# A change to a kernel

A Trainium2 kernel in raw Bass for eight cores. Each change is traced through the code before it is run; then its result is given, and at the end why.

## The inputs

From the reference program:

~~~python
kernel_name = 'mk_metaformer_d1_conv_nchw256_r2_6f81c8'
~~~

The reference program's inputs, by name, type and shape, before any split over the cores:

~~~text
x: float32 [4, 128, 32, 256]
L0_conv_Wq: float32 [256, 256]
L0_conv_bq: float32 [256]
L0_conv_Wk: float32 [256, 256]
L0_conv_W1: float32 [16, 128]
L0_conv_W2: float32 [128, 16]
L0_ffn_Wr: float32 [128, 8]
L0_ffn_br: float32 [8]
L0_ffn_W1: float32 [8, 128, 128]
L0_ffn_b1: float32 [8, 128]
L0_ffn_g1: float32 [8, 128]
L0_ffn_be1: float32 [8, 128]
L0_ffn_m1: float32 [8, 128]
L0_ffn_v1: float32 [8, 128]
L0_ffn_W2: float32 [8, 128, 128]
L0_ffn_b2: float32 [8, 128]
L0_ffn_g2: float32 [8, 128]
L0_ffn_be2: float32 [8, 128]
L0_ffn_m2: float32 [8, 128]
L0_ffn_v2: float32 [8, 128]
L0_ffn_Wo: float32 [8, 128, 128]
L0_ffn_bo: float32 [8, 128]
~~~

## The kernel

This version passes the check below. Parts that the changes do not touch are left out, as marked.

~~~python
from contextlib import ExitStack
import numpy as np
import concourse.bass as bass
from concourse import mybir
F32 = mybir.dt.float32
F32R = mybir.dt.float32r
ALU = mybir.AluOpType
ACT = mybir.ActivationFunctionType
AX_X = mybir.AxisListType.X
CORES = 8
P = 128
B, C, T, F = 4, 128, 32, 256
HEADS = 8
HD = F // HEADS
R = 16
E = 8
FH = F // P
TL = P // HD
TQ = T // TL
N = T * HD
BANK = 512
HALVES = N // BANK
PAIR = 2
CPB = TQ // PAIR
NCH = B * CPB
TPC = HEADS * PAIR
RING = 4
UNITS = B * E * HALVES
UPB = E * HALVES
WHOLE = UPB // 2
STORE = 32
OUT_SLOTS = 4
SPLIT_LAG = 6
LEAD = 5
LN_C_EPS = 1e-6
LN_T_EPS = 1e-5
BN_EPS = 1e-3
SCALE = float(HD) ** -0.5
LN_EXP_TABLES = "natural_log_exp_and_others"
CONST_COLS = (P, HD, P)
CONST_AT = np.cumsum((0,) + CONST_COLS).tolist()
STATS_PARTS = 4
VECTOR_STEPS = ("prm_var", "centre_weights", "stats", "var", "centre", "k_copy", "top", "gate_sum", "se_relu", "gate", "x1",
                "norm_t", "xn_low", "logits_add", "low1", "route_shift", "route_share")
POOL_STEPS = ("params", "fold", "low_weights", "pick", "xn_first")
SCALAR_STEPS = ("prm_root", "high_weights", "root", "q_copy", "exp", "se_exp", "attn_T_copy", "root_t", "x1_copy", "xn_rest",
                "xn_copy", "relu1", "relu2", "route_exp", "route_copy")
TENSOR_STEPS = ("prepare", "sum", "proj", "scores", "key_rows", "se1", "se2", "attn_T", "values", "x1_T", "xn_T", "logits",
                "layer1", "layer2", "route_T")
PLAN = {
# ... lines 51 to 107 left out
    "layer2": (31, 37, 44, 51, 55, 58, 62, 65, 67, 73, 77, 80, 85, 89, 92, 94, 98, 101, 104, 106, 108, 111, 115, 119,
        122, 124, 126, 130, 132, 135, 137, 138),
    "route_T": (129,),
}
def in_order(steps):
    return [(s, i) for _, s, i in sorted((place, s, i) for s in steps for i, place in enumerate(PLAN[s]) if place is not None)]
def rest_steps():
    steps, weighed, added, n = [], 0, 0, UNITS - STORE
    def add(upto, seconds):
        nonlocal weighed, added
        while added < min(upto, seconds if seconds == UNITS else seconds - SPLIT_LAG):
            while weighed < min(added + 1 + LEAD, seconds):
                steps.append(("weigh", weighed))
                weighed += 1
            steps.append((3, added))
            added += 1
    add(1, STORE)
    for i in range(n):
        u = STORE + i
        goal = 1 + (UNITS - 1) * (i + 1) // n
        if u + 1 < UNITS:
            steps.append((1, u + 1))
        add(added + (goal - added) // 2, u)
        steps.append((2, u))
        add(goal, u)
    add(UNITS, UNITS)
    return steps
REST = rest_steps()
def build_program(bacc):
    nc = bacc.Bacc("TRN2", target_bir_lowering=False, num_devices=CORES)
    def dram(name, shape, kind="ExternalInput"):
        return nc.dram_tensor(name, shape, F32, kind=kind)
    x_pos = dram("x_pos", [NCH, P, HEADS * C * PAIR]).ap()
    x_own_in = dram("x_own_in", [P, B, TQ, C]).ap()
# ... lines 142 to 156 left out
    with ctx:
        def sem(name):
            return ctx.enter_context(nc.semaphore(name))
        def scope():
            s = ExitStack()
            def sb(name, shape, dt=F32):
                return s.enter_context(nc.sbuf_tensor(name, shape, dt))
            return s, sb
        whole, sb = scope()
# ... lines 166 to 170 left out
        w_hi = [sb(f"w{n}_hi", [P, E, P], F32R) for n in range(2)]
        w_lo = [sb(f"w{n}_lo", [P, E, P], F32R) for n in range(2)]
# ... lines 173 to 177 left out
        b2_col = sb("b2_col", [P, E])
        bo = sb("bo_sb", [E, C])
        ps = ctx.enter_context(nc.psum_tensor("ps", [P, 8, BANK], F32))
        s_p, sb = scope()
# ... lines 182 to 187 left out
        s_h, sb = scope()
        ctx.enter_context(s_h)
        h2 = [sb(f"h2_{i}", [P, BANK]) for i in reversed(range(STORE))][::-1]
        s_a, sb = scope()
# ... lines 192 to 236 left out
        wr = sb("wr_sb", [C, E])
        wr_centred = sb("wr_centred", [C, E])
        s_a.close()
        s_d, sb = scope()
        h2_hi = sb("h2_hi", [P, OUT_SLOTS, BANK], F32R)
        h2_lo = sb("h2_lo", [P, OUT_SLOTS, BANK], F32R)
        wo_raw = sb("wo_raw", [P, E, P])
        w_hi.append(sb("wo_hi", [P, E, P], F32R))
        w_lo.append(sb("wo_lo", [P, E, P], F32R))
        route_T = sb("route_T", [E, N])
        w_buf = sb("w_buf", [P, E, N])
        bo_sum = sb("bo_sum", [C, N])
        s_d.close()
# ... lines 250 to 252 left out
        def bank1(u):
            return (1, 7)[u % 2]
        def bank2(u):
            return 2 if u < STORE or u % 2 == 0 else 0
        def before(bank, u):
            return max((v for v in range(u) if bank(v) == bank(u)), default=-1)
        def acc(b, j):
            return ps[:, 3 + 2 * (b % 2) + j]
        def tile(i):
            return tok_ps[:, i // 4, (i % 4) * C:(i % 4 + 1) * C]
        def logits_ps(b):
            bank = tok_ps[:, 0] if b < B - 1 else ps[:, 0]
            return bank[:, 0:TQ * E].rearrange("p (i e) -> p i e", e=E)
        def head(h):
            return att_ps[:, h // 4, (h % 4) * C:(h % 4 + 1) * C]
        def place(u):
            return u // UPB, u % UPB // HALVES, u % HALVES
        def columns(j):
            return slice(j * BANK, (j + 1) * BANK)
        def weighed_by_pool(u):
            return u % 2 == 1
        x_loaded = [sem(f"x_loaded{i}") for i in range(RING)]
        small_loaded = sem("small_loaded")
        consts_loaded = sem("consts_loaded")
        prm_loaded = sem("prm_loaded")
        w_loaded = [sem(f"w_loaded{n}") for n in range(3)]
        chan_loaded = [sem(f"chan_loaded{b}") for b in range(B)]
# ... lines 280 to 294 left out
        xm_ready = sem("xm_ready")
# ... lines 296 to 331 left out
        route_T_loaded = sem("route_T_loaded")
        route_loaded = [sem(f"route_loaded{e}") for e in range(E)]
# ... lines 334 to 343 left out
        w_lo_ready = sem("w_lo_ready")
        z1_full = sem("z1_full")
        h1_ready = sem("h1_ready")
        h1_hi_ready = sem("h1_hi_ready")
        h1_lo_ready = sem("h1_lo_ready")
        z2_full = sem("z2_full")
        h2_ready = sem("h2_ready")
        weighed_dve = sem("weighed_dve")
        weighed_pool = sem("weighed_pool")
        h2_hi_ready = sem("h2_hi_ready")
        h2_lo_ready = sem("h2_lo_ready")
        acc_added = sem("acc_added")
        bo_loaded = sem("bo_loaded")
        bo_sum_full = sem("bo_sum_full")
        bo_sum_ready = sem("bo_sum_ready")
        bo_added = sem("bo_added")
        out_ready = sem("out_ready")
        out_stored = sem("out_stored")
        K_FIRST = HEADS // FH // 2
        Q_COPIES = FH + HEADS // FH - K_FIRST
        XN_FIRST = TQ // 2
        SMALL = 6
        W1, W2, WO = range(3)
        BO_AT = 10
        def chunk_view(k):
            return ring[:, k % RING].rearrange("p (h c j) -> p h c j", h=HEADS, j=PAIR)
        def wait(eng, signal, value):
            if value > 0:
                eng.wait_ge(signal, value)
        def newton_step(eng, link, v, y, t, out_, signal):
            link(eng.tensor_tensor(t, v, y, ALU.mult))
            link(eng.tensor_tensor(t, t, y, ALU.mult))
            link(eng.tensor_scalar(t, t, -0.5, 1.5, ALU.mult, ALU.add))
            eng.tensor_tensor(out_, y, t, ALU.mult).then_inc(signal, 1)
        def wait_read1(eng, u):
            if 0 <= u < WHOLE:
                eng.wait_ge(h1_ready, u + 1)
            elif u >= WHOLE:
                eng.wait_ge(h1_lo_ready, u - WHOLE + 1)
        def weighed(u):
            return (weighed_pool, u // 2 + 1) if weighed_by_pool(u) else (weighed_dve, u // 2 + 1)
        def weigh(eng, u, signal):
            b, e, j = place(u)
            eng.wait_ge(route_loaded[e], 16)
            eng.wait_ge(h2_ready, u + 1)
            eng.tensor_tensor(h2[u % STORE][:], h2[u % STORE][:], w_buf[:, e, columns(j)], ALU.mult).then_inc(signal, 1)
        with nc.Block() as block:
            @block.sync
            def _(sp):
                def load_chunk(k):
                    if k >= RING:
                        sp.wait_ge(chunk_used, k - RING + 1)
                    sp.dma_start(ring[:, k % RING], x_pos[k]).then_inc(x_loaded[k % RING], 16)
                def load_own(b):
                    wait(sp, x1_pos_ready, HALVES * (b - 1))
                    sp.dma_start(x_own[:, b % 2], x_own_in[:, b]).then_inc(own_loaded[b], 16)
                    sp.dma_start(x1[:, b], x_chan[:, b]).then_inc(chan_loaded[b], 16)
                load_chunk(0)
                sp.dma_start(consts[:], consts_in).then_inc(consts_loaded, 16)
                load_chunk(1)
                sp.dma_start(prm[:, 0:5], prm_in).then_inc(prm_loaded, 16)
                load_chunk(2)
                load_chunk(3)
                sp.dma_start(wqk[:], wqk_in).then_inc(small_loaded, 16)
                sp.dma_start(bq_col[:], bq_in).then_inc(small_loaded, 16)
                sp.dma_start(se1_T[:], se1_in).then_inc(small_loaded, 16)
                sp.dma_start(se2_T[:], se2_in).then_inc(small_loaded, 16)
                sp.dma_start(br_bc[:], br_in.to_broadcast([P, E])).then_inc(small_loaded, 16)
                sp.dma_start(wr[:], wr_in).then_inc(small_loaded, 16)
                sp.dma_start(w_raw[W1][:], w_ins[W1]).then_inc(w_loaded[W1], 16)
                load_own(0)
                for k in range(RING, NCH):
                    load_chunk(k)
                    if k == 4:
                        sp.dma_start(w_raw[W2][:], w_ins[W2]).then_inc(w_loaded[W2], 16)
                    if k == 5:
                        sp.wait_ge(prm_ready, 1)
                        sp.dma_start(bn_rows[0:2].rearrange("n (e u) -> (n e) u", e=E), prm[:, 5]).then_inc(bn_stored, 16)
                        sp.dma_start(bn_rows[2].rearrange("(e u) -> e u", e=E), prm[0:E, 7]).then_inc(bn_stored, 16)
                    if k == 6:
                        sp.wait_ge(bn_stored, 32)
                        for i, row in enumerate((0, 2, 1)):
                            sp.dma_start(bn_bc[:, i].rearrange("p e u -> p (e u)"),
                                         bn_rows[row].unsqueeze(0).to_broadcast([P, E * P])).then_inc(bn_bc_loaded[i], 16)
                    if k == 9:
                        load_own(1)
                    if k == 14:
                        load_own(2)
                load_own(3)
                sp.wait_ge(chunk_used, NCH)
                sp.dma_start(wo_raw[:], w_ins[WO]).then_inc(w_loaded[WO], 16)
                sp.dma_start(bo[:], bo_in).then_inc(bo_loaded, 16)
                sp.wait_ge(route_T_copied, 1)
                sp.dma_start(route_rows.rearrange("e (i p) -> i e p", p=P),
                             route_rows_sb[:]).then_inc(route_stored, 16)
                sp.wait_ge(route_stored, 16)
                sp.dma_start(w_buf[:, 0], route_rows[0].unsqueeze(0).to_broadcast([P, N])).then_inc(route_loaded[0], 16)
                sp.dma_start(route_T[:], route_rows[:]).then_inc(route_T_loaded, 16)
                for e in range(1, E):
                    sp.dma_start(w_buf[:, e], route_rows[e].unsqueeze(0).to_broadcast([P, N])).then_inc(route_loaded[e], 16)
                for b in range(B):
                    for j in range(HALVES):
                        sp.wait_ge(out_ready, HALVES * b + j + 1)
                        sp.dma_start(out[:, b, columns(j)], x1[:, b, columns(j)]).then_inc(out_stored, 16)
                sp.wait_ge(out_stored, 16 * HALVES * B)
            @block.gpsimd
            def _(pool):
                chained = [0]
                def link(op):
                    chained[0] += 1
                    op.then_inc(pool_chain, 1)
                    pool.wait_ge(pool_chain, chained[0])
                def picks(k):
                    b, q = divmod(k, CPB)
                    own = rstd[:, b, q].rearrange("p h j -> p (h j)")
                    pool.wait_ge(guess_ready, k + 1)
                    newton_step(pool, link, var[:, k % 2], guess[:, k % 2], newton[:], own, rstd_ready)
                    pool.wait_ge(rstd_ready, k + 1)
                    wait(pool, chunk_used, k - 1)
                    pool.tensor_tensor(pick[:, k % 2].rearrange("p h j f -> p (h j) f"),
                                       own.unsqueeze(2).to_broadcast([P, TPC, HD]),
                                       column_of.unsqueeze(1).to_broadcast([P, TPC, HD]), ALU.mult).then_inc(pick_ready, 1)
                b_, g_, m_, v_, be_, scale_, shift_, tmp_ = (prm[:, i] for i in range(8))
                def fold_params():
                    pool.wait_ge(prm_guess, 1)
                    newton_step(pool, link, v_, scale_, tmp_, shift_, prm_rstd)
                    pool.wait_ge(prm_rstd, 1)
                    link(pool.tensor_tensor(b_, b_, m_, ALU.subtract))
                    link(pool.tensor_tensor(scale_, shift_, g_, ALU.mult))
                    link(pool.tensor_tensor(b_, b_, scale_, ALU.mult))
                    link(pool.tensor_tensor(shift_, b_, be_, ALU.add))
                    pool.tensor_scalar(tmp_, shift_, 1.0 / C, None, ALU.mult).then_inc(prm_ready, 1)
                def fold_weights(step):
                    n, op = ((W1, ALU.mult), (W1, ALU.add), (W2, ALU.mult))[step]
                    pool.wait_ge(bn_bc_loaded[step], 16)
                    if step == 0:
                        pool.wait_ge(w1_centred, 2)
                    if step == 1:
                        pool.wait_ge(bn_bc_used, 1)
                    if step == 2:
                        pool.wait_ge(w_loaded[W2], 16)
                    pool.tensor_tensor(w_raw[n][:], w_raw[n][:], bn_bc[:, step], op).then_inc(bn_bc_used, 1)
                def low_weights(n):
                    raw = wo_raw if n == WO else w_raw[n]
                    pool.wait_ge(w_hi_ready, n + 1)
                    pool.tensor_tensor(w_lo[n][:], raw[:], w_hi[n][:].bitcast(F32), ALU.subtract).then_inc(w_lo_ready, 1)
# ... lines 490 to 497 left out
                for s, b in in_order(POOL_STEPS):
# ... lines 499 to 506 left out
                    if s == "xn_first":
                        pool.wait_ge(norm_t_ready, b + 1)
                        wait(pool, xn_T_full, HALVES * b)
                        for i in range(XN_FIRST):
                            op = pool.tensor_scalar(xn_pos[:, i], x1_pos[:, i], rstd_t[:, i:i + 1], shift_t[:, i:i + 1],
                                                   ALU.mult, ALU.add)
                        op.then_inc(xn_first_ready, 1)
                def add_bo(b):
                    if b == 0:
                        for j in range(HALVES):
                            pool.wait_ge(bo_sum_ready, j + 1)
                    pool.tensor_tensor(x1[:, b], x1[:, b], bo_sum[:], ALU.add).then_inc(bo_added, 1)
                for layer, u in REST:
                    if layer == "weigh":
                        if weighed_by_pool(u):
                            weigh(pool, u, weighed_pool)
                        if u % UPB == BO_AT:
                            add_bo(u // UPB)
            @block.tensor
            def _(pe):
                def sum_tile(i):
                    k, j = divmod(i, PAIR)
                    b, q = divmod(k, CPB)
                    pe.wait_ge(pick_ready, k + 1)
                    if q == 0 and j == 0:
                        pe.wait_ge(zeroed, 1)
                        wait(pe, xm_ready, b)
                        pe.matmul(ps[:, 0, 0:FH * C], zeros[:], consts[:, 0:FH * C], start=True, stop=False)
                    for h in range(HEADS):
                        quad = (h % 4) * HD
                        mm = pe.matmul(ws_ps[quad:quad + HD, h // 4], pick[:, k % 2, h, j], chunk_view(k)[:, h, :, j],
                                       start=False, stop=(q == CPB - 1 and j == PAIR - 1 and h >= HEADS - 4))
                    if j == PAIR - 1:
                        mm.then_inc(chunk_used, 1)
                def prepare():
                    pe.wait_ge(w_loaded[W1], 16)
                    pe.wait_ge(small_loaded, 16 * SMALL)
                    for j in range(2):
                        pe.matmul(ps[:, bank1(j)], centre, w_raw[W1][:].rearrange("p e u -> p (e u)")[:, columns(j)],
                                  start=True, stop=True)
                    pe.matmul(ps[:, 2, 0:E], centre, wr[:], start=True, stop=True).then_inc(means_full, 1)
                    pe.wait_ge(prm_ready, 1)
                    pe.transpose(ps[:, 2, E:3 * E], prm[:, 6], ident[0:2 * E, 0:2 * E]).then_inc(prm_T_full, 1)
                def layer1(u):
                    b, e, j = place(u)
                    z = ps[:, bank1(u)]
                    if u == 0:
                        pe.wait_ge(w_hi_ready, 1)
                        pe.wait_ge(w_lo_ready, 1)
                        pe.wait_ge(small_ready, 2)
                    wait_read1(pe, before(bank1, u))
                    pe.wait_ge(xn_lo_ready, HALVES * (b + 1))
                    pe.matmul(z, w_hi[W1][:, e], xn_hi[b][:, columns(j)], start=True, stop=False)
                    pe.matmul(z, w_lo[W1][:, e], xn_hi[b][:, columns(j)], start=False, stop=False)
                    pe.matmul(z, w_hi[W1][:, e], xn_lo[b][:, columns(j)], start=False, stop=True).then_inc(z1_full, 1)
                def layer2(u):
                    b, e, j = place(u)
                    z = ps[:, bank2(u)]
                    if u == 0:
                        pe.wait_ge(bn_bc_used, 3)
                        pe.wait_ge(small_ready, 2)
                    wait(pe, h2_ready, before(bank2, u) + 1)
                    if before(bank2, u) < 0:
                        wait(pe, xm_ready, B if u else 0)
                    if u < WHOLE:
                        pe.wait_ge(h1_ready, u + 1)
                        pe.matmul(z, w_raw[W2][:, e], h1[:, u % 2], start=True, stop=True).then_inc(z2_full, 1)
                    else:
                        if u == WHOLE:
                            pe.wait_ge(w_hi_ready, 2)
                            pe.wait_ge(w_lo_ready, 2)
                        pe.wait_ge(h1_hi_ready, u - WHOLE + 1)
                        pe.matmul(z, w_hi[W2][:, e], h1_hi[:, u % 2], start=True, stop=False)
                        pe.matmul(z, w_lo[W2][:, e], h1_hi[:, u % 2], start=False, stop=False)
                        pe.wait_ge(h1_lo_ready, u - WHOLE + 1)
                        pe.matmul(z, w_hi[W2][:, e], h1_lo[:, u % 2], start=False, stop=True).then_inc(z2_full, 1)
                def layer3(u):
                    b, e, j = place(u)
                    if u == 0:
                        pe.wait_ge(w_lo_ready, 3)
                        pe.wait_ge(route_T_loaded, 16)
                        pe.wait_ge(bo_loaded, 16)
                        for i in range(HALVES):
                            pe.matmul(acc(1, i), bo[:], route_T[:, columns(i)], start=True, stop=True).then_inc(bo_sum_full, 1)
                    if e == 0:
                        wait(pe, out_ready, HALVES * (b - 2) + j + 1)
                    if u == UPB:
                        pe.wait_ge(bo_sum_ready, HALVES)
                    pe.wait_ge(h2_hi_ready, u + 1)
                    pe.matmul(acc(b, j), w_hi[WO][:, e], h2_hi[:, u % OUT_SLOTS], start=(e == 0), stop=False)
                    pe.matmul(acc(b, j), w_lo[WO][:, e], h2_hi[:, u % OUT_SLOTS], start=False, stop=False)
                    pe.wait_ge(h2_lo_ready, u + 1)
                    pe.matmul(acc(b, j), w_hi[WO][:, e], h2_lo[:, u % OUT_SLOTS], start=False,
                              stop=(e == E - 1)).then_inc(acc_added, 1)
                layers = {1: layer1, 2: layer2, 3: layer3}
                pe.wait_ge(consts_loaded, 16)
                for s, b in in_order(TENSOR_STEPS):
                    if s == "sum":
                        sum_tile(b)
                    if s == "prepare":
                        prepare()
# ... lines 608 to 615 left out
                    if s == "proj":
                        pe.wait_ge(xm_ready, b + 1)
                        if b == 0:
                            pe.wait_ge(small_loaded, 16 * SMALL)
                        wait(pe, attn_T_ready, b)
                        for i in range(2):
                            for m in range(FH):
# ... lines 623 to 663 left out
                    if s == "xn_T":
                        for j, signal in enumerate((xn_first_ready, xn_rest_ready)):
                            pe.wait_ge(signal, b + 1)
                            pe.wait_ge(x1_ready, HALVES * b + j + 1)
                            for i in range(j * TQ // 2, (j + 1) * TQ // 2):
                                mm = pe.transpose(tile(i), xn_pos[:, i], ident)
                            mm.then_inc(xn_T_full, 1)
                    if s == "logits":
                        pe.wait_ge(x1_ready, HALVES * (b + 1))
                        if b == B - 1:
                            pe.wait_ge(xm_ready, B)
                        else:
                            pe.wait_ge(xn_lo_ready, HALVES * (b + 1))
                        for i in range(TQ):
                            mm = pe.matmul(logits_ps(b)[:, i], x1[:, b, i * P:(i + 1) * P], wr_centred[:],
                                           start=True, stop=True)
                        mm.then_inc(logits_full, 1)
                for layer, u in REST:
                    if layer != "weigh":
                        layers[layer](u)
            @block.scalar
            def _(act):
                chained = [0]
                def root(v, out_, signal):
                    chained[0] += 1
                    act.activation(out_, v, ACT.Ln).then_inc(act_chain, 1)
                    act.wait_ge(act_chain, chained[0])
                    act.activation(out_, out_, ACT.Exp, scale=-0.5).then_inc(signal, 1)
                def high_weights(n):
                    if n == W1:
                        act.wait_ge(bn_bc_used, 2)
                    if n == W2:
                        act.wait_ge(bn_bc_used, 3)
                    if n == WO:
                        act.wait_ge(w_loaded[WO], 16)
                    raw = wo_raw if n == WO else w_raw[n]
                    act.activation(w_hi[n][:], raw[:], ACT.Copy).then_inc(w_hi_ready, 1)
                def relu1(u):
                    z = ps[:, bank1(u)]
                    act.wait_ge(z1_full, u + 1)
                    wait(act, z2_full, u - 1)
                    if u < WHOLE:
                        act.activation(h1[:, u % 2], z, ACT.Relu).then_inc(h1_ready, 1)
                    else:
                        act.activation(h1_hi[:, u % 2], z, ACT.Relu).then_inc(h1_hi_ready, 1)
                def relu2(u):
                    b, e, j = place(u)
                    wait(act, h2_lo_ready, u - STORE + 1)
                    act.wait_ge(z2_full, u + 1)
                    act.activation(h2[u % STORE][:], ps[:, bank2(u)], ACT.Relu, bias=b2_col[:, e:e + 1]).then_inc(h2_ready, 1)
                def high2(u):
                    act.wait_ge(*weighed(u))
                    wait(act, acc_added, u - OUT_SLOTS + 1)
                    act.activation(h2_hi[:, u % OUT_SLOTS], h2[u % STORE][:], ACT.Copy).then_inc(h2_hi_ready, 1)
                def copy_bo_sum():
                    for j in range(HALVES):
                        act.wait_ge(bo_sum_full, j + 1)
                        act.activation(bo_sum[:, columns(j)], acc(1, j), ACT.Copy).then_inc(bo_sum_ready, 1)
                layers = {1: relu1, 2: relu2}
                act.preload_act_table_set(LN_EXP_TABLES)
                for s, b in in_order(SCALAR_STEPS):
                    if s == "root":
                        act.wait_ge(var_ready, b + 1)
                        wait(act, rstd_ready, b - 1)
                        root(var[:, b % 2], guess[:, b % 2], guess_ready)
                    if s == "prm_root":
# ... lines 730 to 767 left out
                    if s == "attn_T_copy":
                        act.wait_ge(attn_T_full, b + 1)
                        wait(act, values_full, HALVES * b)
                        act.activation(attn_T[:], att_ps[:, 1, 0:C], ACT.Copy).then_inc(attn_T_ready, 1)
                    if s == "x1_copy":
                        for j in range(HALVES):
                            act.wait_ge(x1_T_full, HALVES * b + j + 1)
                            act.activation(x1[:, b, columns(j)], tok_ps[:, j], ACT.Copy).then_inc(x1_ready, 1)
                    if s == "root_t":
                        act.wait_ge(var_t_ready, b + 1)
                        root(var_t[:], guess_t[:], guess_t_ready)
                    if s == "xn_rest":
                        act.wait_ge(norm_t_ready, b + 1)
                        wait(act, xn_T_full, HALVES * b)
                        for i in range(XN_FIRST, TQ):
                            op = act.activation(xn_pos[:, i], x1_pos[:, i], ACT.Identity, scale=rstd_t[:, i:i + 1],
                                                bias=shift_t[:, i:i + 1])
                        op.then_inc(xn_rest_ready, 1)
                    if s == "xn_copy":
                        for j in range(HALVES):
                            act.wait_ge(xn_T_full, HALVES * b + j + 1)
                            act.activation(xn_hi[b][:, columns(j)], tok_ps[:, j], ACT.Copy).then_inc(xn_hi_ready, 1)
                for layer, u in REST:
                    if layer in layers:
                        layers[layer](u)
                    if layer == "weigh":
                        if u >= 1:
                            high2(u - 1)
                        if u == LEAD + 1:
                            copy_bo_sum()
                high2(UNITS - 1)
            @block.vector
            def _(dve):
                chained = [0]
                def link(op):
                    chained[0] += 1
                    op.then_inc(dve_chain, 1)
                    dve.wait_ge(dve_chain, chained[0])
                def low1(u):
                    if u >= WHOLE:
                        dve.wait_ge(h1_hi_ready, u - WHOLE + 1)
                        dve.scalar_tensor_tensor(h1_lo[:, u % 2], ps[:, bank1(u)], 0.0, h1_hi[:, u % 2].bitcast(F32), ALU.max,
                                                 ALU.subtract).then_inc(h1_lo_ready, 1)
                def low2(u):
                    dve.wait_ge(h2_hi_ready, u + 1)
                    dve.tensor_tensor(h2_lo[:, u % OUT_SLOTS], h2[u % STORE][:], h2_hi[:, u % OUT_SLOTS].bitcast(F32),
                                      ALU.subtract).then_inc(h2_lo_ready, 1)
                pair = "p (i j) -> p i j"
                def add_experts(b):
                    dve.wait_ge(bo_added, b + 1)
                    for j in range(HALVES):
                        dve.wait_ge(acc_added, UPB * (b + 1) - HALVES + j + 1)
                        dve.tensor_tensor(x1[:, b, columns(j)], acc(b, j), x1[:, b, columns(j)], ALU.add).then_inc(out_ready, 1)
                for s, b in in_order(VECTOR_STEPS):
                    if s == "prm_var":
                        dve.wait_ge(prm_loaded, 16)
                        dve.tensor_scalar(prm[:, 3], prm[:, 3], BN_EPS, None, ALU.add).then_inc(prm_var, 1)
                    if s == "stats":
                        k, part = divmod(b, STATS_PARTS)
                        if part == 0:
                            dve.wait_ge(x_loaded[k % RING], 16 * (k // RING + 1))
                            wait(dve, var_ready, k - 1)
                        for h in range(part * HEADS // STATS_PARTS, (part + 1) * HEADS // STATS_PARTS):
                            op = dve.bn_stats(bn6[:, k % 2, h], chunk_view(k)[:, h].rearrange("p c j -> p (c j)"))
                        if part == STATS_PARTS - 1:
                            op.then_inc(bn_done, 1)
                    if s == "var":
                        dve.wait_ge(bn_done, b + 1)
                        wait(dve, rstd_ready, b - 1)
                        dve.tensor_scalar(var[:, b % 2].rearrange("p (h j) -> p h j", j=PAIR), bn6[:, b % 2, :, 2:6:3],
                                          1.0 / C, LN_C_EPS, ALU.mult, ALU.add).then_inc(var_ready, 1)
                    if s == "low1":
                        low1(b)
# ... lines 841 to 925 left out
                    if s == "norm_t":
# ... lines 927 to 929 left out
                        link(dve.tensor_tensor(shift_t[:].rearrange(pair, j=2), bn6_t[:, :, 1:6:3],
                                               rstd_t[:].rearrange(pair, j=2), ALU.mult))
                        dve.tensor_scalar(shift_t[:], shift_t[:], -1.0, 1.0, ALU.mult, ALU.add).then_inc(norm_t_ready, 1)
                    if s == "xn_low":
                        for j in range(HALVES):
                            dve.wait_ge(xn_hi_ready, HALVES * b + j + 1)
                            dve.tensor_tensor(xn_lo[b][:, columns(j)], tok_ps[:, j], xn_hi[b][:, columns(j)].bitcast(F32),
                                              ALU.subtract).then_inc(xn_lo_ready, 1)
                    if s == "logits_add":
                        dve.wait_ge(logits_full, b + 1)
                        dve.wait_ge(norm_t_ready, b + 1)
                        dst = logits_b if b else logits
                        op = dve.tensor_tensor(dst[:], logits_ps(b),
                                               rstd_t[:].unsqueeze(2).to_broadcast([P, TQ, E]), ALU.mult)
                        if b:
                            link(op)
                            op = dve.tensor_tensor(logits[:], logits[:], logits_b[:], ALU.add)
                        op.then_inc(logits_added, 1)
                for layer, u in REST:
                    if layer == 1:
                        low1(u)
                    if layer == "weigh":
                        if not weighed_by_pool(u):
                            weigh(dve, u, weighed_dve)
                        if u >= 2:
                            low2(u - 2)
                        if u >= UPB and u % UPB == LEAD + 2:
                            add_experts(u // UPB - 1)
                low2(UNITS - 2)
                low2(UNITS - 1)
                add_experts(B - 1)
    return nc
def kernel(**inputs):
    import concourse.bacc as _bacc
    from concourse.bass_utils import run_bass_kernel_spmd as _run
    a = {n: np.asarray(v) for n, v in inputs.items()}
    x = a["x"]
    def tidy(v):
        return np.ascontiguousarray(v)
    consts = tidy(np.concatenate([np.eye(P, dtype=np.float32), np.tile(np.eye(HD, dtype=np.float32), (TL, 1)),
                                  np.full((P, P), 1 / C, np.float32)], 1))
    shared = {
        "consts": consts,
        "se1_T": tidy(a["L0_conv_W1"].T), "se2_T": tidy(a["L0_conv_W2"].T),
        "wr": a["L0_ffn_Wr"], "br": a["L0_ffn_br"].reshape(1, E), "bo": a["L0_ffn_bo"],
        "bn_params": tidy(np.concatenate([np.stack([a[f"L0_ffn_{p}{n}"] for p in ("b", "g", "m", "v", "be")], 1)
                                          for n in (1, 2)], 0)),
        "w1": tidy(a["L0_ffn_W1"].transpose(1, 0, 2)), "w2": tidy(a["L0_ffn_W2"].transpose(1, 0, 2)),
        "wo": tidy(a["L0_ffn_Wo"].transpose(1, 0, 2)),
    }
    in_maps = []
    for core in range(CORES):
        own = np.roll(np.arange(F), -core * HD)
        xr = x[:, :, :, own]
        pos = xr.reshape(B, C, CPB, PAIR, TL, HEADS, HD).transpose(0, 2, 4, 6, 5, 1, 3).reshape(NCH, P, HEADS * C * PAIR)
        wqk = np.stack([a[n][own][:, own].T.reshape(FH, P, F).transpose(1, 0, 2) for n in ("L0_conv_Wq", "L0_conv_Wk")], 1)
        in_maps.append({**shared, "x_pos": tidy(pos),
                        "x_own_in": tidy(xr[:, :, :, 0:HD].reshape(B, C, TQ, P).transpose(3, 0, 2, 1)),
                        "x_chan": tidy(xr[:, :, :, 0:HD].transpose(1, 0, 2, 3).reshape(C, B, N)),
                        "wqk_T": tidy(wqk), "bq_cols": tidy(a["L0_conv_bq"][own].reshape(FH, P).T)})
    r = _run(build_program(_bacc), in_maps, core_ids=list(range(CORES)))
    out = np.empty((B, C, T, F), np.float32)
    for core in range(CORES):
        out[:, :, :, core * HD:(core + 1) * HD] = r.results[core]["out"].reshape(C, B, T, HD).transpose(1, 0, 2, 3)
    return out
~~~

## The check

Each version is built for the chip and then run in the instruction-level simulator with its race detector on. The run must end, and the outputs must be finite and agree with the reference within bounds. A version can fail by a data race, a semaphore race, a deadlock, NaN or inf, wrong values, a read of memory that it has not written, or a refusal by the build. The simulator fills memory that was never written with NaN and refuses most reads of bytes that still belong to an earlier tile. The race detector takes semaphore waits and drains, with what follows from them, as order. Queue order serves between TensorE's matmuls and transposes, except in the row-tile case below; on another engine it does not order a compute instruction's write after an earlier compute instruction's read, whatever the distance. It also counts as data races, when nothing orders them, two engines on one PSUM bank and 32-partition quadrant, reads included; two matmuls from different row tiles of one tiling mode into one bank and quadrant; and two Pool instructions in which different Q7 cores both read or both write the same 16 partitions, the cores being counted from each operand's start partition. A wait on an engine's compute instruction covers its earlier compute instructions. Most reads of SBUF or PSUM bytes last written under another tensor's name are refused, padding included.

## Change 1, to the kernel above

~~~diff
--- before.py
+++ after.py
@@ -30,12 +30,14 @@
 WHOLE = UPB // 2
 STORE = 32
 OUT_SLOTS = 4
-SPLIT_LAG = 6
 LEAD = 5
+ROUNDS = UNITS - STORE
+EARLY_ROUNDS = 28
 LN_C_EPS = 1e-6
 LN_T_EPS = 1e-5
 BN_EPS = 1e-3
 SCALE = float(HD) ** -0.5
+ADD_ORDER = (0, 2, 1, 3)
 LN_EXP_TABLES = "natural_log_exp_and_others"
 CONST_COLS = (P, HD, P)
 CONST_AT = np.cumsum((0,) + CONST_COLS).tolist()
@@ -111,28 +113,10 @@
 }
 def in_order(steps):
     return [(s, i) for _, s, i in sorted((place, s, i) for s in steps for i, place in enumerate(PLAN[s]) if place is not None)]
-def rest_steps():
-    steps, weighed, added, n = [], 0, 0, UNITS - STORE
-    def add(upto, seconds):
-        nonlocal weighed, added
-        while added < min(upto, seconds if seconds == UNITS else seconds - SPLIT_LAG):
-            while weighed < min(added + 1 + LEAD, seconds):
-                steps.append(("weigh", weighed))
-                weighed += 1
-            steps.append((3, added))
-            added += 1
-    add(1, STORE)
-    for i in range(n):
-        u = STORE + i
-        goal = 1 + (UNITS - 1) * (i + 1) // n
-        if u + 1 < UNITS:
-            steps.append((1, u + 1))
-        add(added + (goal - added) // 2, u)
-        steps.append((2, u))
-        add(goal, u)
-    add(UNITS, UNITS)
-    return steps
-REST = rest_steps()
+def stored_split(a):
+    return False
+def stored_by(i):
+    return min(STORE, (STORE * max(0, i) + EARLY_ROUNDS - 1) // EARLY_ROUNDS)
 def build_program(bacc):
     nc = bacc.Bacc("TRN2", target_bir_lowering=False, num_devices=CORES)
     def dram(name, shape, kind="ExternalInput"):
@@ -240,6 +224,8 @@
         s_d, sb = scope()
         h2_hi = sb("h2_hi", [P, OUT_SLOTS, BANK], F32R)
         h2_lo = sb("h2_lo", [P, OUT_SLOTS, BANK], F32R)
+        stored_hi = sb("stored_hi", [P, 2, BANK], F32R)
+        stored_lo = sb("stored_lo", [P, 2, BANK], F32R)
         wo_raw = sb("wo_raw", [P, E, P])
         w_hi.append(sb("wo_hi", [P, E, P], F32R))
         w_lo.append(sb("wo_lo", [P, E, P], F32R))
@@ -257,7 +243,7 @@
         def before(bank, u):
             return max((v for v in range(u) if bank(v) == bank(u)), default=-1)
         def acc(b, j):
-            return ps[:, 3 + 2 * (b % 2) + j]
+            return ps[:, (3 if b < STORE // UPB else 5) + j]
         def tile(i):
             return tok_ps[:, i // 4, (i % 4) * C:(i % 4 + 1) * C]
         def logits_ps(b):
@@ -269,8 +255,6 @@
             return u // UPB, u % UPB // HALVES, u % HALVES
         def columns(j):
             return slice(j * BANK, (j + 1) * BANK)
-        def weighed_by_pool(u):
-            return u % 2 == 1
         x_loaded = [sem(f"x_loaded{i}") for i in range(RING)]
         small_loaded = sem("small_loaded")
         consts_loaded = sem("consts_loaded")
@@ -348,11 +332,14 @@
         h1_lo_ready = sem("h1_lo_ready")
         z2_full = sem("z2_full")
         h2_ready = sem("h2_ready")
-        weighed_dve = sem("weighed_dve")
-        weighed_pool = sem("weighed_pool")
+        stored_weighed = sem("stored_weighed")
+        stored_hi_ready = sem("stored_hi_ready")
+        stored_lo_ready = sem("stored_lo_ready")
+        stored_added = sem("stored_added")
+        fresh_weighed = sem("fresh_weighed")
         h2_hi_ready = sem("h2_hi_ready")
         h2_lo_ready = sem("h2_lo_ready")
-        acc_added = sem("acc_added")
+        fresh_added = sem("fresh_added")
         bo_loaded = sem("bo_loaded")
         bo_sum_full = sem("bo_sum_full")
         bo_sum_ready = sem("bo_sum_ready")
@@ -380,13 +367,8 @@
                 eng.wait_ge(h1_ready, u + 1)
             elif u >= WHOLE:
                 eng.wait_ge(h1_lo_ready, u - WHOLE + 1)
-        def weighed(u):
-            return (weighed_pool, u // 2 + 1) if weighed_by_pool(u) else (weighed_dve, u // 2 + 1)
-        def weigh(eng, u, signal):
-            b, e, j = place(u)
-            eng.wait_ge(route_loaded[e], 16)
-            eng.wait_ge(h2_ready, u + 1)
-            eng.tensor_tensor(h2[u % STORE][:], h2[u % STORE][:], w_buf[:, e, columns(j)], ALU.mult).then_inc(signal, 1)
+        def split_upto(a):
+            return sum(stored_split(v) for v in range(a))
         with nc.Block() as block:
             @block.sync
             def _(sp):
@@ -441,9 +423,9 @@
                 sp.dma_start(route_T[:], route_rows[:]).then_inc(route_T_loaded, 16)
                 for e in range(1, E):
                     sp.dma_start(w_buf[:, e], route_rows[e].unsqueeze(0).to_broadcast([P, N])).then_inc(route_loaded[e], 16)
-                for b in range(B):
+                for n, b in enumerate(ADD_ORDER):
                     for j in range(HALVES):
-                        sp.wait_ge(out_ready, HALVES * b + j + 1)
+                        sp.wait_ge(out_ready, HALVES * n + j + 1)
                         sp.dma_start(out[:, b, columns(j)], x1[:, b, columns(j)]).then_inc(out_stored, 16)
                 sp.wait_ge(out_stored, 16 * HALVES * B)
             @block.gpsimd
@@ -512,16 +494,17 @@
                                                    ALU.mult, ALU.add)
                         op.then_inc(xn_first_ready, 1)
                 def add_bo(b):
-                    if b == 0:
+                    if b == ADD_ORDER[0]:
                         for j in range(HALVES):
                             pool.wait_ge(bo_sum_ready, j + 1)
                     pool.tensor_tensor(x1[:, b], x1[:, b], bo_sum[:], ALU.add).then_inc(bo_added, 1)
-                for layer, u in REST:
-                    if layer == "weigh":
-                        if weighed_by_pool(u):
-                            weigh(pool, u, weighed_pool)
-                        if u % UPB == BO_AT:
-                            add_bo(u // UPB)
+                for u in range(STORE):
+                    b, e, j = place(u)
+                    pool.wait_ge(route_loaded[e], 16)
+                    pool.wait_ge(h2_ready, u + 1)
+                    pool.tensor_tensor(h2[u][:], h2[u][:], w_buf[:, e, columns(j)], ALU.mult).then_inc(stored_weighed, 1)
+                    if u % (UPB // 2) == BO_AT // 2:
+                        add_bo(ADD_ORDER[u // (UPB // 2)])
             @block.tensor
             def _(pe):
                 def sum_tile(i):
@@ -565,9 +548,13 @@
                     if u == 0:
                         pe.wait_ge(bn_bc_used, 3)
                         pe.wait_ge(small_ready, 2)
-                    wait(pe, h2_ready, before(bank2, u) + 1)
-                    if before(bank2, u) < 0:
-                        wait(pe, xm_ready, B if u else 0)
+                    last = before(bank2, u)
+                    if last >= STORE:
+                        pe.wait_ge(h2_lo_ready, last - STORE + 1)
+                    elif last >= 0:
+                        pe.wait_ge(h2_ready, last + 1)
+                    elif u:
+                        pe.wait_ge(xm_ready, B)
                     if u < WHOLE:
                         pe.wait_ge(h1_ready, u + 1)
                         pe.matmul(z, w_raw[W2][:, e], h1[:, u % 2], start=True, stop=True).then_inc(z2_full, 1)
@@ -580,25 +567,40 @@
                         pe.matmul(z, w_lo[W2][:, e], h1_hi[:, u % 2], start=False, stop=False)
                         pe.wait_ge(h1_lo_ready, u - WHOLE + 1)
                         pe.matmul(z, w_hi[W2][:, e], h1_lo[:, u % 2], start=False, stop=True).then_inc(z2_full, 1)
+                def first_of_layer3():
+                    pe.wait_ge(w_lo_ready, 3)
+                    pe.wait_ge(route_T_loaded, 16)
+                    pe.wait_ge(bo_loaded, 16)
+                    for i in range(HALVES):
+                        pe.matmul(acc(B - 1, i), bo[:], route_T[:, columns(i)], start=True, stop=True).then_inc(bo_sum_full, 1)
+                def layer3_stored(a):
+                    b, e, j = place(a)
+                    if e == 0 and b == 1:
+                        pe.wait_ge(out_ready, j + 1)
+                    z = acc(b, j)
+                    if stored_split(a):
+                        n = split_upto(a)
+                        pe.wait_ge(stored_hi_ready, n + 1)
+                        pe.matmul(z, w_hi[WO][:, e], stored_hi[:, n % 2], start=(e == 0), stop=False)
+                        pe.matmul(z, w_lo[WO][:, e], stored_hi[:, n % 2], start=False, stop=False)
+                        pe.wait_ge(stored_lo_ready, n + 1)
+                        pe.matmul(z, w_hi[WO][:, e], stored_lo[:, n % 2], start=False, stop=(e == E - 1)).then_inc(stored_added, 1)
+                    else:
+                        pe.wait_ge(stored_weighed, a + 1)
+                        pe.matmul(z, wo_raw[:, e], h2[a][:], start=(e == 0), stop=(e == E - 1)).then_inc(stored_added, 1)
                 def layer3(u):
                     b, e, j = place(u)
-                    if u == 0:
-                        pe.wait_ge(w_lo_ready, 3)
-                        pe.wait_ge(route_T_loaded, 16)
-                        pe.wait_ge(bo_loaded, 16)
-                        for i in range(HALVES):
-                            pe.matmul(acc(1, i), bo[:], route_T[:, columns(i)], start=True, stop=True).then_inc(bo_sum_full, 1)
-                    if e == 0:
-                        wait(pe, out_ready, HALVES * (b - 2) + j + 1)
-                    if u == UPB:
+                    n = u - STORE
+                    if u == STORE:
                         pe.wait_ge(bo_sum_ready, HALVES)
-                    pe.wait_ge(h2_hi_ready, u + 1)
-                    pe.matmul(acc(b, j), w_hi[WO][:, e], h2_hi[:, u % OUT_SLOTS], start=(e == 0), stop=False)
-                    pe.matmul(acc(b, j), w_lo[WO][:, e], h2_hi[:, u % OUT_SLOTS], start=False, stop=False)
-                    pe.wait_ge(h2_lo_ready, u + 1)
-                    pe.matmul(acc(b, j), w_hi[WO][:, e], h2_lo[:, u % OUT_SLOTS], start=False,
-                              stop=(e == E - 1)).then_inc(acc_added, 1)
-                layers = {1: layer1, 2: layer2, 3: layer3}
+                    if e == 0 and b == B - 1:
+                        pe.wait_ge(out_ready, HALVES + j + 1)
+                    z = acc(b, j)
+                    pe.wait_ge(h2_hi_ready, n + 1)
+                    pe.matmul(z, w_hi[WO][:, e], h2_hi[:, n % OUT_SLOTS], start=(e == 0), stop=False)
+                    pe.matmul(z, w_lo[WO][:, e], h2_hi[:, n % OUT_SLOTS], start=False, stop=False)
+                    pe.wait_ge(h2_lo_ready, n + 1)
+                    pe.matmul(z, w_hi[WO][:, e], h2_lo[:, n % OUT_SLOTS], start=False, stop=(e == E - 1)).then_inc(fresh_added, 1)
                 pe.wait_ge(consts_loaded, 16)
                 for s, b in in_order(TENSOR_STEPS):
                     if s == "sum":
@@ -678,9 +680,17 @@
                             mm = pe.matmul(logits_ps(b)[:, i], x1[:, b, i * P:(i + 1) * P], wr_centred[:],
                                            start=True, stop=True)
                         mm.then_inc(logits_full, 1)
-                for layer, u in REST:
-                    if layer != "weigh":
-                        layers[layer](u)
+                for i in range(ROUNDS + 2):
+                    if i < ROUNDS:
+                        layer2(STORE + i)
+                    if i + 1 < ROUNDS:
+                        layer1(STORE + i + 1)
+                    if i == 0:
+                        first_of_layer3()
+                    for a in range(stored_by(i - 1), stored_by(i)):
+                        layer3_stored(a)
+                    if 1 <= i <= ROUNDS:
+                        layer3(STORE + i - 1)
             @block.scalar
             def _(act):
                 chained = [0]
@@ -708,18 +718,23 @@
                         act.activation(h1_hi[:, u % 2], z, ACT.Relu).then_inc(h1_hi_ready, 1)
                 def relu2(u):
                     b, e, j = place(u)
-                    wait(act, h2_lo_ready, u - STORE + 1)
                     act.wait_ge(z2_full, u + 1)
-                    act.activation(h2[u % STORE][:], ps[:, bank2(u)], ACT.Relu, bias=b2_col[:, e:e + 1]).then_inc(h2_ready, 1)
+                    act.activation(h2[u][:], ps[:, bank2(u)], ACT.Relu, bias=b2_col[:, e:e + 1]).then_inc(h2_ready, 1)
                 def high2(u):
-                    act.wait_ge(*weighed(u))
-                    wait(act, acc_added, u - OUT_SLOTS + 1)
-                    act.activation(h2_hi[:, u % OUT_SLOTS], h2[u % STORE][:], ACT.Copy).then_inc(h2_hi_ready, 1)
+                    n = u - STORE
+                    act.wait_ge(fresh_weighed, n + 1)
+                    wait(act, fresh_added, n - OUT_SLOTS + 1)
+                    act.activation(h2_hi[:, n % OUT_SLOTS], ps[:, bank2(u)], ACT.Relu).then_inc(h2_hi_ready, 1)
+                def high_stored(a):
+                    n = split_upto(a)
+                    act.wait_ge(stored_weighed, a + 1)
+                    if n >= 2:
+                        act.wait_ge(stored_added, max(v for v in range(a) if split_upto(v) == n - 2 and stored_split(v)) + 1)
+                    act.activation(stored_hi[:, n % 2], h2[a][:], ACT.Copy).then_inc(stored_hi_ready, 1)
                 def copy_bo_sum():
                     for j in range(HALVES):
                         act.wait_ge(bo_sum_full, j + 1)
-                        act.activation(bo_sum[:, columns(j)], acc(1, j), ACT.Copy).then_inc(bo_sum_ready, 1)
-                layers = {1: relu1, 2: relu2}
+                        act.activation(bo_sum[:, columns(j)], acc(B - 1, j), ACT.Copy).then_inc(bo_sum_ready, 1)
                 act.preload_act_table_set(LN_EXP_TABLES)
                 for s, b in in_order(SCALAR_STEPS):
                     if s == "root":
@@ -787,15 +802,15 @@
                         for j in range(HALVES):
                             act.wait_ge(xn_T_full, HALVES * b + j + 1)
                             act.activation(xn_hi[b][:, columns(j)], tok_ps[:, j], ACT.Copy).then_inc(xn_hi_ready, 1)
-                for layer, u in REST:
-                    if layer in layers:
-                        layers[layer](u)
-                    if layer == "weigh":
-                        if u >= 1:
-                            high2(u - 1)
-                        if u == LEAD + 1:
-                            copy_bo_sum()
-                high2(UNITS - 1)
+                for i in range(ROUNDS):
+                    if i + 1 < ROUNDS:
+                        relu1(STORE + i + 1)
+                    if i == 0:
+                        copy_bo_sum()
+                    for a in range(stored_by(i - 1), stored_by(i)):
+                        if stored_split(a):
+                            high_stored(a)
+                    high2(STORE + i)
             @block.vector
             def _(dve):
                 chained = [0]
@@ -808,15 +823,31 @@
                         dve.wait_ge(h1_hi_ready, u - WHOLE + 1)
                         dve.scalar_tensor_tensor(h1_lo[:, u % 2], ps[:, bank1(u)], 0.0, h1_hi[:, u % 2].bitcast(F32), ALU.max,
                                                  ALU.subtract).then_inc(h1_lo_ready, 1)
+                def weigh(u):
+                    b, e, j = place(u)
+                    dve.wait_ge(route_loaded[e], 16)
+                    dve.wait_ge(z2_full, u + 1)
+                    dve.scalar_tensor_tensor(ps[:, bank2(u)], ps[:, bank2(u)], b2_col[:, e:e + 1], w_buf[:, e, columns(j)],
+                                             ALU.add, ALU.mult).then_inc(fresh_weighed, 1)
                 def low2(u):
-                    dve.wait_ge(h2_hi_ready, u + 1)
-                    dve.tensor_tensor(h2_lo[:, u % OUT_SLOTS], h2[u % STORE][:], h2_hi[:, u % OUT_SLOTS].bitcast(F32),
-                                      ALU.subtract).then_inc(h2_lo_ready, 1)
+                    n = u - STORE
+                    dve.wait_ge(h2_hi_ready, n + 1)
+                    dve.scalar_tensor_tensor(h2_lo[:, n % OUT_SLOTS], ps[:, bank2(u)], 0.0, h2_hi[:, n % OUT_SLOTS].bitcast(F32),
+                                             ALU.max, ALU.subtract).then_inc(h2_lo_ready, 1)
+                def low_stored(a):
+                    n = split_upto(a)
+                    dve.wait_ge(stored_hi_ready, n + 1)
+                    dve.tensor_tensor(stored_lo[:, n % 2], h2[a][:], stored_hi[:, n % 2].bitcast(F32),
+                                      ALU.subtract).then_inc(stored_lo_ready, 1)
                 pair = "p (i j) -> p i j"
                 def add_experts(b):
-                    dve.wait_ge(bo_added, b + 1)
+                    dve.wait_ge(bo_added, ADD_ORDER.index(b) + 1)
                     for j in range(HALVES):
-                        dve.wait_ge(acc_added, UPB * (b + 1) - HALVES + j + 1)
+                        done = UPB * (b + 1) - HALVES + j + 1
+                        if b < STORE // UPB:
+                            dve.wait_ge(stored_added, done)
+                        else:
+                            dve.wait_ge(fresh_added, done - STORE)
                         dve.tensor_tensor(x1[:, b, columns(j)], acc(b, j), x1[:, b, columns(j)], ALU.add).then_inc(out_ready, 1)
                 for s, b in in_order(VECTOR_STEPS):
                     if s == "prm_var":
@@ -945,19 +976,21 @@
                             link(op)
                             op = dve.tensor_tensor(logits[:], logits[:], logits_b[:], ALU.add)
                         op.then_inc(logits_added, 1)
-                for layer, u in REST:
-                    if layer == 1:
-                        low1(u)
-                    if layer == "weigh":
-                        if not weighed_by_pool(u):
-                            weigh(dve, u, weighed_dve)
-                        if u >= 2:
-                            low2(u - 2)
-                        if u >= UPB and u % UPB == LEAD + 2:
-                            add_experts(u // UPB - 1)
-                low2(UNITS - 2)
-                low2(UNITS - 1)
-                add_experts(B - 1)
+                for i in range(ROUNDS):
+                    weigh(STORE + i)
+                    if i + 1 < ROUNDS:
+                        low1(STORE + i + 1)
+                    for a in range(stored_by(i - 1), stored_by(i)):
+                        if stored_split(a):
+                            low_stored(a)
+                    low2(STORE + i)
+                    if i == EARLY_ROUNDS // 2:
+                        add_experts(0)
+                    if i == UPB:
+                        add_experts(2)
+                    if i == EARLY_ROUNDS:
+                        add_experts(1)
+                add_experts(3)
     return nc
 def kernel(**inputs):
     import concourse.bacc as _bacc
~~~

### Trace

1. The hunks in order.
- Constants: `SPLIT_LAG` goes; `ROUNDS`=32, `EARLY_ROUNDS`=28 and `ADD_ORDER` come. `rest_steps` is replaced by `stored_split` (always False) and `stored_by`.
- SBUF: `stored_hi` and `stored_lo` enter `s_d`, 4 KiB each, ahead of `wo_raw`.
- PSUM: `acc` is banks 3/4 for b<2 and banks 5/6 for b>=2.
- Semaphores: three are removed and six added.
- SP: stores follow `ADD_ORDER`.
- Pool: weighs units 0..31 only and adds bo in the new order.
- TensorE: `layer2` waits, `first_of_layer3`, `layer3_stored`, `layer3`, rounds.
- ScalarE: `relu2`, `high2`, `copy_bo_sum`, rounds.
- VectorE: `weigh` in PSUM, `low2`, `add_experts`, rounds.

2. Unit coverage. The printed `layer2` plan has 32 entries, units 0..31. The old rest began with `(1, 33)` then `(2, 32)`, so `layer1(32)` belongs to the plan. The new rounds issue layer2 for 32..63 and layer1 for 33..63. `layer3` runs for i=1..32, giving units 32..63; round 33 is empty. `stored_by`: i=0 gives 0, 1 gives 2, 14 gives 475//28=16, 15 gives 18, 27 gives 31, 28 gives 32. Each stored unit is taken once.

3. Is bank 2 or 0 overwritten too early? `layer2(32)`: last=31, `h2_ready` >= 32, every relu2 done. `layer2(33)`: bank 0, no predecessor, waits `xm_ready` B. Logits of b=3 also live in bank 0, but `first_of_layer3`, earlier on the TensorE queue, waited `route_T_loaded`, which follows routing and so the read of the logits. `layer2(34)`: last=32, `h2_lo_ready` >= 1. `layer2(63)`: last=61, >= 30. `low2` waits on `h2_hi_ready`, so its completion covers the ScalarE read too. Both banks are free when rewritten.

4. The in-place PSUM chain. `weigh` waits `z2_full` u+1 and `route_loaded[e]`, then writes (z+b2)*w over z. `high2` waits `fresh_weighed` n+1 and reads it. `low2` waits `h2_hi_ready` n+1. The three accesses never overlap in one bank. Operand legality: one PSUM tensor, one SBUF tensor and a [P,1] SBUF pointer scalar, all from partition 0, with an fp32 PSUM output; the Trainium skill's page "PSUM — Partial Sum Buffer" allows one PSUM tensor input and 4-byte writes. `b2_col` was used by relu2 behind `z2_full` alone, and `weigh` holds that same signal, downstream of `small_ready` 2. Values: route shares are softmax shares and not negative, so relu((z+b2)w) equals w*relu(z+b2). The low part takes max with 0 before subtracting, which matches.

5. Slots of `h2_hi`/`h2_lo`. n=3: no wait. n=4: `fresh_added` >= 1, the matmuls of n=0 done, and these had waited for low2 of n=0. n=31: >= 28. `low2` inherits this through `h2_hi_ready`. Both WAR edges are covered.

6. Layer-1 slots. `relu1(33)` waits `z2_full` >= 32, so layer2(31) has left h1 slot 1. `low1(33)` follows through `h1_hi_ready`. `layer1(33)` needs `h1_lo_ready` for unit 31, bank 7, issued in the plan. These conditions are unchanged for later units.

7. Can round 0 deadlock? TensorE: layer2(32), layer1(33), the bo matmuls. ScalarE: relu1(33), copy_bo_sum, high2(32). VectorE: weigh(32), low1(33), low2(32). relu1(33) needs layer1(33), copy_bo_sum needs the bo matmuls, high2 needs weigh(32). No arrow points backwards. Pool at u=5 waits `bo_sum_ready`, while TensorE in round 0 asks for no stored unit. Round 1 asks for `stored_weighed` 1 and 2, ahead of that wait.

8. Middle round. Round 14: TensorE does layer2(46), layer1(47), stored 15, layer3(45). VectorE does weigh(46), low1(47), low2(46), then `add_experts(0)` waits `stored_added` 15, 16 and `bo_added` 1. high2(46) needs `fresh_added` 11, from TensorE round 11. Round 15: layer2(47) has its low1 from VectorE round 14; stored units 16, 17 wait `out_ready` 1, 2. The cycle question closes there.

9. Fresh accumulators. Round 16: `add_experts(2)` waits `fresh_added` 48-2+j+1-32 = 15, 16; count 16 comes from layer3(47), TensorE round 16, whose inputs date from VectorE round 15. Round 17: `layer3(48)` waits `out_ready` 3; round 18: `layer3(49)` waits 4. Banks 5/6 first hold the bo sum; `layer3(32)` waits `bo_sum_ready` 2 before replacing it.

10. Last adds. Round 28: `add_experts(1)` waits `stored_added` 31, 32, and stored unit 31 is in TensorE round 28. The final add waits `fresh_added` 31, 32. bo order on Pool: u=5,13,21,29 give b=0,2,1,3; the index in `ADD_ORDER` supplies counts 1,2,3,4. SP uses n for `out_ready`, so b=2 goes out at 3, 4. Order and counts agree.

11. Stored matmuls: `wo_raw` and `h2[a]` are both F32, as in the early layer2. `wo_raw` is ordered through `w_lo_ready` 3, then `w_hi_ready`, then `w_loaded[WO]`. `h2[a]` is ordered through `stored_weighed`, and nothing rewrites it. The `stored_split` branches are dead, so the never-written `stored_hi`/`stored_lo` are never read. Each bank holds one accumulation group, and start/stop fall on e=0 and e=7.

12. Pool writes `x1` after `bo_sum_ready`, which follows first_of_layer3 and all routing reads. Weighing and adding use full partitions from 0. No core mismatch arises.

13. Space. `s_d` was 8+8+12+4+32+4 = 68 KiB and becomes 76; h2 is 64 KiB. Visible persistent tensors are w_hi/w_lo 16 KiB, b2_col and bo. If x1 (16), four xn_hi and xn_lo (32), h1_hi/h1_lo (8) and consts all lie in `whole`, the bytes before are 75424+65536+69632 = 210592, and after are 218784, above about 208 KiB. Their allocation lines are left out; the xn tensors are indexed as lists, and an early one may share bytes with late h2 tiles. The total cannot be formed, so this stays the main exposure.

14. Relocation. `wo_raw`, `w_lo[2]`, `route_T` and `w_buf` move up by 8 KiB over `s_a` bytes. `wo_raw` now lies at 24-28 KiB and `wo_lo` at 32-36. The ring is 32 KiB, but which `s_a` tensor follows it and when it dies are in omitted lines. `w_buf` and `route_T` arrive after routing, so only `wo_raw`, `wo_lo` or `wo_hi` could be early. This stays open without evidence of a fault.

15. Weighing. Every printed count, slot and bank closes. The riskiest new access is the in-place `weigh` of PSUM with ScalarE and TensorE on the same bank, closed by `act.wait_ge(fresh_weighed, n + 1)` and `pe.wait_ge(h2_lo_ready, last - STORE + 1)`. The leading alternative is a refusal for space, with an overlay race behind it. The forecast is a pass with real doubt about the 8 KiB.

Verdict before the run: it passes the check (chance of passing: 66 in 100).

### Result

The version passed the check. It also gave the right result on a Trainium2 chip.

## Why change 1 passed

A near version deadlocked:

~~~text
DeadlockException: Deadlock detected!
simulate(): machine quiescent with 7 timeline(s) still parked — deadlock:
  Core 0: DVE waits for PE, PE waits for DVE.
  Core 0: DVE is stuck at I-3327 (TensorScalarPtr, kernel.py:830): z2_full (Sem195) is 48 and must be >= 49. PE I-1726 (Matmult, kernel.py:569) would add 1, but comes 10 instructions after I-1711, where PE is stuck; 15 more instructions would add to it.
  Core 0: PE is stuck at I-1711 (EventSemaphore, just before kernel.py:590): out_ready (Sem209) is 0 and must be >= 1. DVE I-3332 (TensorTensor, kernel.py:851) would add 1, but comes 3 instructions after I-3327, where DVE is stuck; 7 more instructions would add to it.
[cut]
~~~

From that version to this one:

~~~diff
--- before.py
+++ after.py
@@ -984,10 +984,11 @@
                         if stored_split(a):
                             low_stored(a)
-                        if a == UPB + 2:
-                            add_experts(0)
-                    if i == UPB + 1:
+                    low2(STORE + i)
+                    if i == EARLY_ROUNDS // 2:
+                        add_experts(0)
+                    if i == UPB:
                         add_experts(2)
-                    low2(STORE + i)
-                add_experts(1)
+                    if i == EARLY_ROUNDS:
+                        add_experts(1)
                 add_experts(3)
     return nc
~~~

The easiest place to break is the handover of banks 3/4. In round 15 TensorE reaches `layer3_stored(16)`, whose `pe.wait_ge(out_ready, j + 1)` needs `add_experts(0)`. Everything later on the TensorE queue, including `layer2(48)`, sits behind it.

`if i == EARLY_ROUNDS // 2: add_experts(0)` puts the add in VectorE round 14. It needs `stored_added` 15 and 16. Stored unit 15 falls in TensorE round 14 (`stored_by(13)` is 15, `stored_by(14)` is 16), ahead of the wait, so no cycle forms.

The near version tied the add to `a == UPB + 2`, unit 18, which `stored_by` places in round 16 (18 to 19), after `weigh(48)`. The message shows exactly this. DVE I-3327 waits for `z2_full` 49 with units 0 to 47 done, while PE I-1711 waits for `out_ready` 1. The missing increment, DVE I-3332, comes three instructions after the stuck one.

The rule comes from the code and the message: each engine stops at a wait in its own program order, so the releasing add must precede any VectorE wait on work that TensorE queues behind `out_ready`.

The bank 5/6 handover also closes. `add_experts(2)` in round 16 needs `fresh_added` 16, from `layer3(47)` in TensorE round 16. The wait for `out_ready` 3 comes in round 17. The chip run was right too.

The trace in hindsight. Step 8 decided it: it placed `add_experts(0)` in VectorE round 14, stored unit 15 in TensorE round 14 and the `out_ready` waits in round 15. Step 9 did the same for banks 5/6. Step 15 nevertheless named the in-place `weigh` as the riskiest access; the near run shows that the placement of the add was the fragile spot.

Step 2 misstates one detail: the old `REST` began with six `weigh` entries (units 0 to 5) and `(3, 0)`, and `(1, 33)` and `(2, 32)` were only its first layer-1 and layer-2 entries. The conclusion that `layer1(32)` belongs to the plan is unaffected.

Step 13 supposed a layout that would total 218784 bytes. The build accepted the kernel, so that supposition about left-out allocations does not hold. Step 14's overlay doubt, also resting on left-out lines, is settled for this version by the pass. Step 4's non-negative shares rest on left-out routing code; the values agreed.

To carry over. When a loop is rescheduled across engines and accumulator banks are reused, work out the round of each releasing add and of each wait it releases, and check that the releasing engine need not pass, ahead of that add, a wait on work queued behind the wait it releases.
